# A change to a kernel

A Trainium2 kernel in raw Bass. Each change is traced through the code before it is run; then its result is given, and at the end why.

## The inputs

From the reference program:

~~~python
kernel_name = 'mk_decoder_preln_d2_seqx_r4_db0a2b'
~~~

The reference program's inputs, by name, type and shape:

~~~text
x: float32 [16, 112, 256]
ctx_1024: float32 [16, 375, 256]
mask_Bx1xSxS2_if1: int32 [16, 1, 112, 375]
mask_Bx1xSxS2_bk0: bool [16, 1, 112, 375]
L0_attn_qkv_w: float32 [3072, 256]
L0_attn_z_w: float32 [1024, 256]
L0_attn_b_w: float32 [8, 256]
L0_attn_a_w: float32 [8, 256]
L0_attn_conv_w: float32 [3072, 1, 4]
L0_attn_dt_bias: float32 [8]
L0_attn_A_log: float32 [8]
L0_attn_norm_w: float32 [128]
L0_attn_out_w: float32 [256, 1024]
L0_xattn_Wv: float32 [256, 256]
L0_xattn_Wk: float32 [256, 256]
L0_xattn_Wq: float32 [256, 256]
L0_xattn_Wo: float32 [256, 256]
L0_xattn_bo: float32 [256]
L0_ffn_gate_w: float32 [8, 256]
L0_ffn_gate_b: float32 [8]
L0_ffn_expert_w: float32 [8, 256, 256]
L0_ffn_expert_b: float32 [8, 256]
L1_attn_Wq: float32 [256, 256]
L1_attn_Wk: float32 [256, 256]
L1_attn_Wv: float32 [256, 256]
L1_xattn_Wq: float32 [256, 256]
L1_xattn_bq: float32 [256]
L1_xattn_Wk: float32 [256, 256]
L1_xattn_bk: float32 [256]
L1_xattn_Wv: float32 [256, 256]
L1_xattn_bv: float32 [256]
L1_xattn_Wo: float32 [256, 256]
L1_xattn_bo: float32 [256]
L1_ffn_w1_w: float32 [1024, 256]
L1_ffn_w1_s: float32 [1024]
L1_ffn_w2_w: float32 [1024, 256]
L1_ffn_w2_s: float32 [1024]
L1_ffn_h1_w: float32 [1024, 1024]
L1_ffn_h1_s: float32 [1024]
L1_ffn_h2_w: float32 [1024, 1024]
L1_ffn_h2_s: float32 [1024]
L1_ffn_w3_w: float32 [256, 1024]
L1_ffn_w3_s: float32 [256]
~~~

## The kernel

This version passes the check below. Parts that the changes do not touch are left out, as marked.

~~~python
from contextlib import ExitStack
import numpy as np
import concourse.bass as bass
from concourse import mybir
F32 = mybir.dt.float32
BF16 = mybir.dt.bfloat16
I32 = mybir.dt.int32
U8 = mybir.dt.uint8
ACT = mybir.ActivationFunctionType
ALU = mybir.AluOpType
AXX = mybir.AxisListType.X
B, T, D = 16, 112, 256
S2 = 375
KD = D // 128
G = 4
GT = G * T
NG = B // G
HEADS, DK = 8, 128
TAPS = 4
XH, XD = 16, 16
CK = 125
NC = S2 // CK
EXPERTS = 8
HID = 1024
HT = HID // 128
QT = HT // 2
# ... lines 27 to 32 stand in the diff
PAIRS = T // PAIR
HALF = BLOCK // 2
NEAR, MID, FAR = PAIR, 2 * PAIR, 3 * PAIR
AHEAD = 8
RINGS = 9
SMALL_DONE = 2 * HALF + 2
UNITS = HEADS * NG
ALL = B * HEADS
LN_GDN, LN_MOE, LN_ATTN, LN_FFN = 0, 4, 8, 12
SIGNALS = """
w_first kq_w0 kq_w1 vz_w0 vz_w1 w_moe w_x1 w_ffn x_in0 x_in1 x_in2 x_in3 c_ident c_ba c_gdn setup_dve setup_act setup_pool out_done hidden_w0 hidden_w1
ln ln_rstd xn lnT lnT_act lnT_dve
ba ba_in soft_plus gates
zeros proj_kq tap_kq conv_kq proj_vz tap_v conv_v cum_ps cum_w cum_in0 cum_in1 logs kk tanh sz gamma gam kq N0 QG vtok W0
# ... lines 47 to 53 stand in the diff
"""
def nth(unit, per, n=0):
    return unit * per + n + 1
class Box:
    pass
def p3(ap):
# ... lines 60 to 64 left out
def heads_of(ap):
    return ap.rearrange("p (h t) -> p h t", h=XH)
def memory(nc, ctx):
    k = Box()
    def sb(name, shape, dt=F32):
        return ctx.enter_context(nc.sbuf_tensor(name, shape, dt))
    k.x = sb("x", [T, B, D])
    k.ident = sb("ident", [128, 128])
# ... lines 73 to 84 left out
    k.gdn_out_w = sb("gdn_out_w", [128, HEADS, D])
    k.xw = [{n: sb(f"x{n}{l}", [128, KD, D]) for n in ("q", "k", "v", "o")} for l in range(2)]
    k.xb_row = [sb(f"xo_bias{l}", [128, D]) for l in range(2)]
    k.xb_col = sb("xb_col", [128, 3, KD])
    k.q_keep = sb("q_keep", [128, 4])
    k.k_keep = sb("k_keep", [128, 4])
    k.k_bias = sb("k_bias", [128, 4])
# ... lines 92 to 98 stand in the diff
    k.expert_b = sb("expert_b", [EXPERTS, D])
    k.attn_w = sb("attn_w", [128, KD, 3 * D])
    k.w12 = sb("w12", [128, 2, KD, HID])
    k.hw = [sb(f"h{n}_w", [128, HT, HID]) for n in (1, 2)]
    k.w3 = sb("w3", [128, HT, D])
    k.hid_s = sb("hid_s", [128, 4, HT])
    k.w3_s = sb("w3_s", [T, D])
# ... lines 106 to 109 left out
    k.xn = sb("xn", [T, G, D])
    k.xT = sb("xT", [128, KD, GT])
    k.big_a = sb("big_a", [128, HT, GT])
    k.big_b = sb("big_b", [128, HT, GT])
    k.silu = sb("silu", [128, 2, GT])
    k.small = sb("small", [T, 16, G * EXPERTS])
    k.soft = sb("soft", [128, G, T])
    mixed = sb("mixed", [128, GT])
    k.soft_max = sb("soft_max", [T, 4, G])
    k.ps = ctx.enter_context(nc.psum_tensor("ps", [128, 8, 512], F32))
# ... lines 120 to 124 left out
    k.On = k.xn[:, 0:2, :].rearrange("p a b -> p (a b)")
# ... lines 126 to 175 left out
    k.PTx = [room(NC * T, 0) for _ in range(8)]
    k.even = late[96:128, taken[0] - 8 * NC * T:taken[0]]
    k.mask_W = [room(NC * T, 0, I32, CK) for _ in range(2)]
    k.Kx = [room(2 * KD * S2, 1).rearrange("p (z k t) -> p z k t", z=2, k=KD)]
    k.Vx = [room(NC * XH * 32, 1).rearrange("p (c h d) -> p c h d", c=NC, h=XH) for _ in range(2)]
    k.Kx.append(room(2 * KD * S2, 1).rearrange("p (z k t) -> p z k t", z=2, k=KD))
# ... lines 182 to 190 stand in the diff
    k.PTs = k.big_a[0:T, 4, :]
    def cut(ap, n, words):
        return [ap[:, i * words:(i + 1) * words] for i in range(n)]
    flat_kq = kq_w[:, :, :].rearrange("p a b -> p (a b)")
    silu = k.silu[:, :, :].rearrange("p a b -> p (a b)")
# ... lines 196 to 215 left out
        ins = dve.bn_stats(k.stats[:, j, :], k.x[:, first + j, :])
# ... lines 217 to 219 left out
        ins = dve.bn_aggr(k.mean_var[:, j, :], k.stats[:, j, :])
# ... lines 221 to 226 left out
        ins = dve.tensor_scalar(k.xn[:, j, :], k.x[:, first + j, :], k.mean_var[:, j, 0:1], k.rstd[:, j:j + 1],
                                ALU.subtract, ALU.mult)
# ... lines 229 to 238 left out
        ins = pe.transpose(k.ps[:, bank, j * T:(j + 1) * T], k.xn[:, j, c * 128:(c + 1) * 128], k.ident[0:T, 0:T])
    ins.then_inc(s["lnT"], 1)
def ln_copy(eng, k, s, n, c, bank, dst, done):
    eng.wait_ge(s["lnT"], nth(n, KD, c))
    if done == "lnT_act":
        eng.activation(dst, k.ps[:, bank, 0:GT], ACT.Copy).then_inc(s[done], 1)
    else:
        eng.tensor_copy(dst, k.ps[:, bank, 0:GT]).then_inc(s[done], 1)
# ... lines 247 to 265 left out
        ins = dve.bn_stats(stats[:, q, :], k.x[:, q, :])
# ... lines 267 to 269 left out
        ins = dve.bn_aggr(mean_var[:, q, :], stats[:, q, :])
# ... lines 271 to 281 left out
        ins = dve.tensor_scalar(start_xn(k, g)[:, j, :], k.x[:, q, :], mean_var[:, q, 0:1], rstd[:, q:q + 1],
                                ALU.subtract, ALU.mult)
# ... lines 284 to 291 left out
def start_dve_gate_out(dve, k, s):
# ... lines 293 to 297 left out
    dve.scalar_tensor_tensor(k.gate_rows[:, 1], t2.rearrange("p s h -> p h s"), -1.0,
                             k.decay[:, :].unsqueeze(2).to_broadcast([T, HEADS, B]), ALU.mult, ALU.mult).then_inc(s["gates"], 1)
def start_dve_bias(dve, k, s):
# ... lines 301 to 303 left out
    dve.scalar_tensor_tensor(k.gate_rows[:, 0], bb.rearrange("p s h -> p h s"), -1.0,
                             k.ps[0:T, 6, 0:ALL].rearrange("p (h s) -> p h s", h=HEADS), ALU.mult, ALU.subtract).then_inc(s["gates"], 1)
# ... lines 306 to 310 left out
def start_act_cum(act, k, s):
    act.wait_ge(s["cum_ps"], 1)
    act.activation(k.cum_rows, k.ps[0:ALL, 5, 0:T], ACT.Copy).then_inc(s["setup_act"], 1)
# ... lines 314 to 320 left out
def start_pe_turn(pe, k, s, g):
    pe.wait_ge(s["xn"], g + 1)
    if g >= 2:
        pe.wait_ge(s["lnT_act"], g - 1)
        pe.wait_ge(s["lnT_dve"], g - 1)
# ... lines 326 to 329 left out
def start_pe_gates(pe, k, s, g):
    if g == 0:
        pe.wait_ge(s["c_ba"], 48)
    pe.wait_ge(s["lnT_act"], g + 1)
    pe.wait_ge(s["lnT_dve"], g + 1)
# ... lines 335 to 340 left out
def start_act_copy(act, k, s, g):
    for c, done in enumerate(("lnT_act", "lnT_dve")):
        act.wait_ge(s["lnT"], nth(g, KD, c))
        act.activation(k.gdn_xT[:, g, c, :], k.ps[:, turn_banks(g)[c], 0:GT], ACT.Copy).then_inc(s[done], 1)
def start_act_soft_plus(act, k, s):
# ... lines 346 to 352 left out
    act.activation(t1, t1, ACT.Ln, bias=1.0).then_inc(s["soft_plus"], 1)
    act.wait_ge(s["soft_plus"], 3)
    act.activation(bb, bb, ACT.Ln, bias=1.0).then_inc(s["soft_plus"], 1)
# ... lines 356 to 376 left out
def invert_half_row(dve, k, s, h, t):
# ... lines 378 to 385 left out
    else:
        dve.wait_ge(s["tri"], first)
        tmp = k.tri_tmp[:, 0:2 * t * t].rearrange("p (e c m) -> p e c m", e=2, c=t)
        dve.tensor_tensor(tmp, N[:, :, 0:t, t].unsqueeze(2).to_broadcast([128, 2, t, t]), inverse[:, :, 0:t, 0:t],
                          ALU.mult).then_inc(s["tri"], 1)
        dve.wait_ge(s["tri"], first + 1)
        dve.tensor_reduce(inverse[:, :, 0:t, t], tmp, AXX, ALU.add).then_inc(s["tri"], 1)
def join_halves(dve, k, s, h, part):
    first = SMALL_DONE * h + 2 * HALF - 3 + 2 * part
    N = k.NI[:, 0:BLOCK * BLOCK].rearrange("p (m t) -> p t m", m=BLOCK)
# ... lines 396 to 399 left out
    if part == 0:
        rows, cols, to = inverse[:, 0:HALF, 0:HALF], N[:, HALF:, 0:HALF], between
    else:
        rows, cols, to = between, inverse[:, HALF:, HALF:].rearrange("p n t -> p t n"), inverse[:, 0:HALF, HALF:]
    dve.wait_ge(s["tri"], first)
    dve.tensor_tensor(tmp, rows.unsqueeze(2).to_broadcast(shape), cols.unsqueeze(1).to_broadcast(shape), ALU.mult).then_inc(s["tri"], 1)
# ... lines 406 to 411 left out
def join(eng, k, s, h, part):
# ... lines 413 to 416 left out
    def product(rows, cols):
        eng.tensor_tensor(tmp, halves(rows).unsqueeze(2).to_broadcast([128, HALF, BLOCK, BLOCK]),
                          cols.rearrange("p (a b) -> p a b", a=BLOCK).unsqueeze(1).to_broadcast([128, HALF, BLOCK, BLOCK]),
                          ALU.mult).then_inc(s["pair"], 1)
# ... lines 421 to 437 left out
def gdn_pe(pe, k, s):
    ps = k.ps
# ... lines 440 to 467 left out
    def values(f, slot):
# ... lines 469 to 474 left out
        elif slot == 8:
            if is_late(f - 1):
                pe.wait_ge(s["N0"], UNITS)
                pe.wait_ge(s["sz"], f)
            elif f >= 2:
                pe.wait_ge(s["gdn_x"], f - 1)
# ... lines 481 to 486 left out
    def solve(u, part):
        h, g = u // NG, u % NG
        M, R = k.M[u % 2], k.R[u % 2]
        if part == "M":
            pe.wait_ge(s["N0"], u + 1)
            pe.wait_ge(s[f"dn_in{h % 2}"], 192 * (h // 2 + 1))
            if is_late(u):
                pe.wait_ge(s["QG"], UNITS)
# ... lines 495 to 527 left out
    def out_of(u):
        pe.wait_ge(s["R_sum"], u + 1)
        pe.wait_ge(s["W0"], u + 1)
        if u:
            pe.wait_ge(s["On"], u)
# ... lines 533 to 536 left out
    def tail(u, slot):
        if slot == 2:
            pe.wait_ge(s["On"], u + 1)
            pe.wait_ge(s["sz"], min(u + 2, UNITS))
            if is_late(u):
                pe.wait_ge(s["gdn_x"], u)
# ... lines 543 to 545 left out
        elif slot == 4:
            pe.wait_ge(s["gated"], u + 1)
            if u:
                pe.wait_ge(s["gdn_x"], u)
# ... lines 550 to 611 left out
    for u in range(UNITS - AHEAD, UNITS):
# ... lines 613 to 620 left out
        else:
            pe.wait_ge(s["sz"], UNITS)
# ... lines 623 to 639 left out
def gdn_act(act, k, s):
    ps = k.ps
    def keys(a, slot):
# ... lines 643 to 645 left out
        if slot == 0:
            act.wait_ge(s["proj_kq"], 2 * a + 1)
            act.activation(kT, ps[:, k_bank, 0:GT], ACT.Copy, scale=k.taps[:, h, 1, TAPS - 1:TAPS]).then_inc(s["tap_kq"], 1)
        elif slot == 2:
            act.wait_ge(s["proj_kq"], 2 * a + 2)
            act.activation(qT, ps[:, q_bank, 0:GT], ACT.Copy, scale=k.taps[:, h, 0, TAPS - 1:TAPS]).then_inc(s["tap_kq"], 1)
# ... lines 652 to 656 left out
    def values(f, slot):
        h = f // NG
        if slot == 6:
            act.wait_ge(s["proj_vz"], 2 * f + 1)
            act.activation(k.vT, ps[:, 3, 0:GT], ACT.Copy, scale=k.taps[:, h, 2, TAPS - 1:TAPS]).then_inc(s["tap_v"], 1)
        elif slot == 8:
            act.wait_ge(s["proj_vz"], 2 * f + 2)
            act.activation(k.zT, ps[:, gate_z_bank(f), 0:GT], ACT.Tanh, scale=0.5).then_inc(s["tanh"], 1)
        elif slot == 13:
# ... lines 666 to 668 left out
            act.activation(k.W0[f % 2], ps[0:T, 3, 0:G * DK], ACT.Copy).then_inc(s["W0"], 1)
    def solve(u, part):
        if part == "R":
# ... lines 672 to 674 left out
            act.activation(k.R[u % 2], p3(ps[0:T, 7, 0:GT]), ACT.Copy).then_inc(s["R"], 1)
        elif part == "A":
# ... lines 677 to 679 left out
            act.activation(k.A[0:FAR], four(ps[0:FAR, 5, 0:G * FAR])[:, :, NEAR:], ACT.Copy).then_inc(s["A"], 1)
    def squares(u):
        act.wait_ge(s["O"], u + 1)
        for j in range(G):
            ins = act.activation(k.On[:, j * DK:(j + 1) * DK], ps[0:T, 6, j * DK:(j + 1) * DK], ACT.Square, scale=DK ** -0.5,
                                 accum_out=k.var_eps[:, j:j + 1])
        ins.then_inc(s["squares"], 1)
    def scale_out(u):
# ... lines 688 to 690 left out
        ins.then_inc(s["On"], 1)
# ... lines 692 to 749 left out
def gdn_dve(dve, k, s):
    ps = k.ps
    def other_taps(h, n, bank, dst, tapped, done, at):
        dve.wait_ge(s[tapped[0]], tapped[1])
        for i in range(1, TAPS):
            dve.scalar_tensor_tensor(p3(dst)[:, :, i:], p3(ps[:, bank, 0:GT])[:, :, 0:T - i],
                                     k.taps[:, h, n, TAPS - 1 - i:TAPS - i], p3(dst)[:, :, i:], ALU.mult, ALU.add).then_inc(s[done], 1)
            if i < TAPS - 1:
                dve.wait_ge(s[done], at + i)
    def keys(a, slot):
# ... lines 760 to 766 left out
        elif slot == 4:
# ... lines 768 to 773 left out
            dve.tensor_tensor(p3(k.N0[a % RINGS]), p3(ps[0:T, k_bank, 0:GT]), k.gam[a % 2], ALU.mult).then_inc(s["N0"], 1)
        elif slot == 10:
# ... lines 776 to 779 left out
            dve.tensor_tensor(p3(k.QG[a % RINGS]), p3(ps[0:T, q_bank, 0:GT]), k.gam[a % 2], ALU.mult).then_inc(s["QG"], 1)
    def values(f, slot):
# ... lines 782 to 784 left out
        elif slot == 9:
# ... lines 786 to 788 left out
            dve.scalar_tensor_tensor(k.sz[f % 2], k.zT, 1.0, ps[:, gate_z_bank(f), 0:GT], ALU.add, ALU.mult).then_inc(s["sz"], 1)
    def solve(u, part):
        y_ps = four(ps[0:FAR, 5, 0:G * FAR])
        if part == "M":
# ... lines 793 to 795 left out
            dve.tensor_tensor(k.M[u % 2], four(ps[0:T, matrix_bank(u), 0:G * FAR]),
                              k.off_blocks[:, 0:FAR].unsqueeze(1).to_broadcast([T, G, FAR]), ALU.mult).then_inc(s["M"], 1)
# ... lines 798 to 806 left out
    def tail(u, slot):
        g = u % NG
        if slot == 3:
            dve.wait_ge(s["oT"], u + 1)
            if u == 0:
                dve.wait_ge(s["setup_dve"], 1)
            dve.scalar_tensor_tensor(k.oT, ps[:, 4, 0:GT], k.norm_w[:, 0:1], k.sz[u % 2], ALU.mult, ALU.mult).then_inc(s["gated"], 1)
        elif slot == 5:
# ... lines 815 to 820 left out
            ins.then_inc(s["gdn_x"], 1)
    def rows(h, ts):
# ... lines 823 to 837 left out
    for a in range(1, AHEAD + 1):
# ... lines 839 to 855 left out
        if a == 2:
            dve.tensor_scalar(k.norm_w[:, :], k.norm_w[:, :], -0.5, None, ALU.mult).then_inc(s["setup_dve"], 1)
# ... lines 858 to 913 left out
    for slot in (3, 5):
        if slot == 5:
            dve.memset(k.even, EVEN).then_inc(s["setup_dve"], 1)
            mask_weights(dve, k, s, 0, 0)
        tail(UNITS - 1, slot)
def gdn_pool(pool, k, s):
    def logs(a):
# ... lines 921 to 925 left out
        pool.tensor_tensor(cum, cum, k.gate_rows[:, 0, h, G * g:G * g + G].unsqueeze(2).to_broadcast([T, G, T]), ALU.add).then_inc(s["logs"], 1)
        pool.wait_ge(s["logs"], 2 * a + 1)
        pool.tensor_scalar(cum, cum, 0.0, None, ALU.min).then_inc(s["logs"], 1)
    def gammas(a):
# ... lines 930 to 932 left out
        pool.tensor_tensor(k.gam[a % 2], p3(k.gamma), k.minus_upto[:, :].unsqueeze(1).to_broadcast([T, G, T]), ALU.mult).then_inc(s["gam"], 1)
    def root(u):
        pool.wait_ge(s["squares"], u + 1)
# ... lines 936 to 970 left out
def gdn_sp(sp, k, s, a):
    def cumulative(unit):
# ... lines 973 to 977 left out
        sp.dma_start(k.cum[unit % 2], k.cum_d[h, G * g:G * g + G].unsqueeze(0).to_broadcast([T, G, T])).then_inc(s[f"cum_in{unit % 2}"], 16)
# ... lines 979 to 1033 left out
    def weights(name, h):
# ... lines 1035 to 1039 left out
    for u in range(-AHEAD, UNITS):
# ... lines 1041 to 1058 left out
        if is_unit(f) and f % NG == 0 and 1 <= f // NG < HEADS - 1:
            sp.wait_ge(s["proj_vz"], 2 * f)
            weights("vz", f // NG + 1)
# ... lines 1062 to 1070 left out
QUADS = 4
RING = 8
POOL_BANKS = 6
LN_NEXT = (LN_MOE, LN_FFN)
def is_sequence(c):
    return 0 <= c < B
def quad_at(step):
    return step // QUADS, step % QUADS
def score_bank(Q, r):
# ... lines 1080 to 1085 stand in the diff
    n = l * B + seq
    sp.dma_start(k.ctx[n % 2][:, :, 0:S2], a["ctxT"][seq]).then_inc(s[f"ctx{n % 2}"], 16)
    if n >= 2:
        sp.wait_ge(s["mask"], n - 1)
    sp.dma_start(k.mask_raw[l][n % 2], a[f"mask{l}"][seq]).then_inc(s[f"mask_in{n % 2}"], 16)
    if n >= 2:
        sp.wait_ge(s["mask_W"], n - 1)
    sp.dma_start(k.maskT_raw[l][n % 2], a[f"maskT{l}"][seq]).then_inc(s[f"mask_in{n % 2}"], 16)
def cross_sp(sp, k, s, a, l):
    base = l * B
    if l == 0:
        sp.wait_ge(s["proj_kq"], 2 * UNITS)
        sp.wait_ge(s["proj_vz"], 2 * UNITS)
        cross_in_sp(sp, k, s, a, 0, 0)
        sp.wait_ge(s["O"], UNITS)
# ... lines 1101 to 1103 left out
    for seq in range(2 if l == 0 else 0, B):
        sp.wait_ge(s["v_proj"], base + seq - 1)
        cross_in_sp(sp, k, s, a, l, seq)
def cross_head_pe(pe, k, s, l, part):
    ps, w, n = k.ps, k.xw[l], l * B
# ... lines 1109 to 1134 left out
def cross_head_act(act, k, s, l, part):
# ... lines 1136 to 1145 left out
    elif part == 2:
        act.activation(k.Vx[n % 2][0:CK + 1, 2, :, 0:XD], heads_of(k.ps[0:CK + 1, HEAD_V, KD * T:KD * T + D]), ACT.Copy).then_inc(s["V"], 1)
# ... lines 1148 to 1151 left out
def cross_norm_act(act, k, s, l, seq, bank):
    n = l * B + seq
    act.wait_ge(s["xnT"], n + 1)
    act.activation(k.xT[:, :, 0:T], k.ps[:, bank, 0:KD * T].rearrange("p (k t) -> p k t", k=KD), ACT.Copy).then_inc(s["xT"], 1)
def cross_keys_act(act, k, s, l, seq, m, bank):
    n = l * B + seq
    act.wait_ge(s["k_proj"], 2 * n + m + 1)
    if n >= 2:
        act.wait_ge(s["ST"], XH * (n - 1))
    for z in range(2):
        bias = k.k_bias[:, 2 * m + z:2 * m + z + 1] if l else k.k_keep[:, 2 + z:3 + z]
        act.activation(k.Kx[n % 2][:, z, m, :], k.ps[:, bank, 0:S2], ACT.Identity, scale=k.k_keep[:, z:z + 1],
                       bias=bias).then_inc(s["k_sb"], 1)
def cross_queries_act(act, k, s, l, seq, bank):
    n = l * B + seq
    act.wait_ge(s["q_proj"], n + 1)
    if n >= 2:
        act.wait_ge(s["S"], XH * (n - 1))
        act.wait_ge(s["qx"], QUADS * (n - 1))
    for z in range(2):
# ... lines 1172 to 1175 left out
        else:
            for m in range(KD):
                ins = act.activation(k.Qz[n % 2][:, z, m, :], k.ps[:, bank, m * T:(m + 1) * T], ACT.Identity, scale=keep,
                                     bias=k.q_bias[:, 2 * m + z:2 * m + z + 1])
    ins.then_inc(s["qz"], 1)
def cross_head_dve(dve, k, s, l, part):
    if part == 0 and l == 0:
        dve.wait_ge(s["w_first"], W_FIRST)
        dve.wait_ge(s["gdn_x"], UNITS - NG + 1)
        cross_norm_dve(dve, k, s, 0, 0, 0)
        dve.wait_ge(s["R_ps"], UNITS)
        dve.wait_ge(s["proj_vz"], 2 * UNITS)
        dve.memset(k.neg_max, 0.0)
        for p in range(2):
            dve.memset(k.Vx[p][96:, :, :, XD:], float(S2)).then_inc(s["setup_dve"], 1)
            dve.wait_ge(s["setup_dve"], 2 + p)
            ins = dve.memset(k.Vx[p][0:CK, :, :, XD:], 1.0)
        ins.then_inc(s["setup_dve"], 1)
        dve.wait_ge(s["setup_dve"], 4)
# ... lines 1195 to 1210 left out
def mask_weights(dve, k, s, l, seq):
    n = l * B + seq
    dve.wait_ge(s[f"mask_in{n % 2}"], 32 * (n // 2 + 1))
    if n >= 2:
        dve.wait_ge(s["weights"], 3 * QUADS * (n - 1))
        dve.wait_ge(s["weights0"], QUADS * (n - 1))
# ... lines 1217 to 1220 left out
def cross_norm_dve(dve, k, s, l, seq, part):
# ... lines 1222 to 1230 left out
    else:
# ... lines 1232 to 1234 left out
        dve.tensor_scalar(k.c_xn, k.x[:, seq, :], k.mean_var[:, 0, 0:1], k.c_rstd[:, :], ALU.subtract, ALU.mult).then_inc(s["c_xn"], 1)
# ... lines 1236 to 1239 left out
def cross_pe(pe, k, s, l):
    ps, w, base = k.ps, k.xw[l], l * B
    last = QUADS * (base + B) - 1
    def scores(seq, q):
        n, m, z = base + seq, q // 2, q % 2
        Q = 4 * n + q
        if q == 0:
            pe.wait_ge(s["k_sb"], 4 * n + 2)
            pe.wait_ge(s["qz"], n + 1)
            if n == B:
                pe.wait_ge(s["V"], 2 * n + 1)
        elif q == 1:
            pe.wait_ge(s["V"], 2 * n + 1)
            if n == B:
                pe.wait_ge(s["attn_x"], 2 * NG)
        elif q == 2:
            pe.wait_ge(s["k_sb"], 4 * n + 4)
        if seq == 0 and q == 1:
            pe.wait_ge(s["k_sb"], 4 * n + 4)
        for r in range(4):
            if Q == 0 and r == 1:
                pe.wait_ge(s["k_sb"], 4)
            if r < 2 and Q:
                pe.wait_ge(s["max"], 4 * Q - 1 + r)
            elif r >= 2 and Q >= 2:
                pe.wait_ge(s["exp"], 4 * Q - 9 + r)
            rows = slice(32 * r, 32 * r + 32)
            pe.matmul(ps[0:T, score_bank(Q, r), 0:S2], k.Qz[n % 2][rows, z, m, :], k.Kx[n % 2][rows, z, m, :],
                      start=True, stop=True).then_inc(s["S"], 1)
    def maxima(seq, q):
        Q = 4 * (base + seq) + q
        pe.wait_ge(s["max"], 4 * Q + 4)
        if Q:
            pe.wait_ge(s["exp"], 4 * Q - 1)
        pe.transpose(ps[:, turned_bank(Q, 0), NC * T:(NC + 1) * T], k.neg_max[:, q % 2, :], k.ident[0:T, 0:T]).then_inc(s["max_T"], 1)
    def turned(seq, q):
# ... lines 1276 to 1278 left out
        if Q:
            pe.wait_ge(s["exp"], 4 * Q)
        if Q < last:
            pe.wait_ge(s["max"], 4 * Q + 6)
        for c in range(NC):
            for r in range(4):
                rows = slice(32 * r, 32 * r + 32)
                ins = pe.matmul(ps[0:CK, turned_bank(Q, r), c * T:(c + 1) * T], k.Kx[n % 2][rows, z, m, c * CK:(c + 1) * CK],
                                k.Qx[Q % 2][rows, :], start=True, stop=True)
                if c == NC - 1:
                    ins.then_inc(s["ST"], 1)
    def apply(seq, q):
        n = base + seq
        Q = 4 * n + q
        pe.wait_ge(s["weights0"], Q + 1)
        pe.wait_ge(s["weights"], 3 * (Q + 1))
# ... lines 1295 to 1319 stand in the diff
        ins.then_inc(s["k_proj"], 1)
    def norm_turn(seq):
        n = base + seq
        pe.wait_ge(s["V"], 2 * n)
        pe.wait_ge(s["c_xn"], n + 1)
        for c in range(KD):
            ins = pe.transpose(ps[:, 7, c * T:(c + 1) * T], k.c_xn[:, c * 128:(c + 1) * 128], k.ident[0:T, 0:T])
        ins.then_inc(s["xnT"], 1)
    def values(n, c, at):
        rows = CK + c // 2
        for i in range(KD):
            ins = pe.matmul(ps[0:rows, 7, at:at + D], k.ctx[n % 2][:, i, c * CK:c * CK + rows],
                            w["v"][:, i, :], start=(i == 0), stop=(i == KD - 1))
        return ins
    def queries(seq):
        n = base + seq
# ... lines 1336 to 1342 left out
    def values_01(seq):
        n = base + seq
        if seq:
            pe.wait_ge(s["k_sb"], 4 * n + 4)
            if seq >= 2:
                pe.wait_ge(s["c_x"], n - 1)
            values(n, 0, 0)
        values(n, 1, D).then_inc(s["v_proj"], 1)
    def values_first():
        if l == 0:
            pe.wait_ge(s["gdn_x"], UNITS)
# ... lines 1354 to 1391 stand in the diff
        n = base + seq
        if q == 0 and is_sequence(seq):
            keys(seq, 1)
        elif q == 1 and is_sequence(seq):
            values_01(seq)
        elif q == 2 and is_sequence(seq + 1):
            queries(seq + 1)
        elif q == 3 and is_sequence(seq + 1):
            keys(seq + 1, 0)
        elif (seq, q) == (B - 1, 2):
# ... lines 1402 to 1408 stand in the diff
            gating_pe(pe, k, s, 0, 4)
    def late(seq, q):
        n = base + seq
        if q == 0 and is_sequence(seq - 2):
# ... lines 1413 to 1424 stand in the diff
        ago, a_q = quad_at(step - 2)
        if step == 1:
            values_first()
        if is_sequence(seq):
            scores(seq, q)
        if is_sequence(before):
            maxima(before, b_q)
        if step:
            early(seq, q)
        if is_sequence(before):
            turned(before, b_q)
        if (seq, q) == (B, 1):
            pe.wait_ge(s["exp"], (l + 1) * B * XH)
            if l == 0:
                expert_pe(pe, k, s, 0, 0)
            else:
                pe.wait_ge(s["w_ffn"], 64)
                pe.wait_ge(s["lnT_dve"], LN_FFN + KD)
# ... lines 1443 to 1463 left out
def cross_act(act, k, s, l):
    ps, base = k.ps, l * B
    def weights(seq, q, r):
        Q = 4 * (base + seq) + q
        act.wait_ge(s["ST"], 4 * Q + r + 1)
        if Q == 0 and r == 0:
            act.wait_ge(s["setup_dve"], 5)
        if Q >= 2:
            act.wait_ge(s["PV"], Q - 1)
        act.activation(k.PTx[(4 * Q + r) % RING][0:CK], ps[0:CK, turned_bank(Q, r), 0:NC * T], ACT.Exp).then_inc(s["exp"], 1)
    def queries(seq):
        n = base + seq
        cross_queries_act(act, k, s, l, seq, 7)
        if n >= 2:
            act.wait_ge(s["PV"], 4 * (n - 1))
        act.activation(k.Vx[n % 2][0:CK + 1, 2, :, 0:XD], heads_of(ps[0:CK + 1, 7, KD * T:KD * T + D]), ACT.Copy).then_inc(s["V"], 1)
    def values_01(seq):
        n = base + seq
        act.wait_ge(s["v_proj"], n + 1)
        act.activation(k.Vx[n % 2][0:CK, 0:2, :, 0:XD], ps[0:CK, 7, :].rearrange("p (c h d) -> p c h d", c=2, h=XH),
                       ACT.Copy).then_inc(s["V"], 1)
    def middle(seq, q):
# ... lines 1486 to 1503 stand in the diff
        n = base + seq
        if q == 0 and seq and is_sequence(seq):
            cross_keys_act(act, k, s, l, seq, 1, 7)
        elif q == 1 and is_sequence(seq):
            values_01(seq)
        elif l and (seq, q) == (B, 1):
# ... lines 1510 to 1520 stand in the diff
                gating_act(act, k, s, 0, 3)
            elif l == 0 and seq == B:
                gating_act(act, k, s, 0, 11)
            elif l and seq == B:
                ffn_act_gate(act, k, s, 0, 1)
        elif q == 3 and is_sequence(seq + 1):
            cross_keys_act(act, k, s, l, seq + 1, 0, 7)
        if is_sequence(before):
            for r in range(3):
                weights(before, b_q, r)
        middle(seq, q)
        if is_sequence(before):
            weights(before, b_q, 3)
        if l == 0 and (seq, q) == (B, 0):
            gating_act(act, k, s, 0, 9)
def cross_dve(dve, k, s, l):
    ps, base = k.ps, l * B
    def maximum(seq, q, r):
# ... lines 1539 to 1547 left out
        at = 32 * r + (XD if q % 2 == 0 else 0)
        dve.tensor_tensor_reduce(k.masked[r % 2], ps[0:T, score_bank(Q, r), 0:S2], k.mask_add[n % 2], -1.0, 3.0e38, ALU.add, ALU.min,
                                 k.neg_max[:, q % 2, at:at + 1]).then_inc(s["max"], 1)
    def less_maximum(seq, q):
        n, m, z = base + seq, q // 2, q % 2
# ... lines 1553 to 1556 left out
        dve.tensor_tensor(k.Qx[Q % 2], k.Qz[n % 2][:, z, m, :], ps[:, turned_bank(Q, 0), NC * T:(NC + 1) * T], ALU.add).then_inc(s["qx"], 1)
    def weights(seq, q):
        n = base + seq
        Q = 4 * n + q
        if q == 0:
            dve.wait_ge(s["mask_W"], n + 1)
# ... lines 1563 to 1578 stand in the diff
        dve.wait_ge(s["x_bias"], n + 1)
        dve.tensor_tensor(k.x[:, seq, :], k.x[:, seq, :], ps[0:T, 7, 0:D], ALU.add).then_inc(s["c_x"], 1)
    for step in range((B + 1) * QUADS + 1):
        seq, q = quad_at(step)
        before, b_q = quad_at(step - 1)
# ... lines 1584 to 1602 stand in the diff
            cross_norm_dve(dve, k, s, l, seq + 1, 1)
        if is_sequence(seq):
            maximum(seq, q, 3)
        if step == 0:
            cross_norm_dve(dve, k, s, l, 1, 0)
        if q == 1 and is_sequence(seq + 1):
            context_sum(dve, k, s, base + seq + 1)
        elif q == 2 and is_sequence(seq + 1):
# ... lines 1611 to 1645 left out
def cross_pool(pool, k, s, l):
    base = l * B
    def weights(seq, q, r):
# ... lines 1649 to 1652 left out
        pool.wait_ge(s["exp"], 4 * Q + r + 1)
        P = k.PTx[(4 * Q + r) % RING][0:CK]
        pool.tensor_tensor(P.bitcast(I32), P.bitcast(I32), k.mask_W[n % 2], ALU.mult).then_inc(s["weights"], 1)
    def mask(seq):
        n = base + seq
        pool.wait_ge(s[f"mask_in{n % 2}"], 32 * (n // 2 + 1))
        if n >= 2:
            pool.wait_ge(s["max"], XH * (n - 1))
        pool.tensor_scalar(k.mask_add[n % 2], k.mask_raw[l][n % 2], 0.0, NEG, ALU.is_equal, ALU.mult).then_inc(s["mask"], 1)
    def add_bias(seq):
        pool.wait_ge(s["c_xn"], base + seq + 1)
        pool.tensor_tensor(k.x[:, seq, :], k.x[:, seq, :], k.xb_row[l][0:T, :], ALU.add).then_inc(s["x_bias"], 1)
    mask(0)
    add_bias(0)
    for step in range((B + 1) * QUADS + 1):
        seq, q = quad_at(step)
        before, b_q = quad_at(step - 1)
# ... lines 1670 to 1689 left out
def gating_pe(pe, k, s, g, piece):
    ps, xT = k.ps, k.moe_xT[g % 2]
    if piece == 3:
        ln_pe(pe, k, s, LN_MOE + g, 6)
    elif piece == 4:
        pe.wait_ge(s["lnT_act"], LN_MOE + g + 1)
        pe.wait_ge(s["lnT_dve"], LN_MOE + g + 1)
# ... lines 1697 to 1710 left out
    elif piece == 12:
# ... lines 1712 to 1715 left out
        ins.then_inc(s["bias"], 1)
def expert_pe(pe, k, s, g, n):
    ps, j, e, bank = k.ps, n // 4, 2 * (n % 4), n % 4
# ... lines 1719 to 1721 left out
        ins = pe.matmul(ps[0:T, bank, :], k.moe_xT[g % 2][:, c, j * T:(j + 1) * T], k.expert_w[:, c, e * D:(e + 2) * D],
                        start=(c == 0), stop=(c == KD - 1))
    ins.then_inc(s["expert"], 1)
BEGUN = 4
def experts_pe(pe, k, s):
    pe.wait_ge(s["c_x"], B)
# ... lines 1728 to 1737 left out
def gating_act(act, k, s, g, piece):
# ... lines 1739 to 1746 left out
    elif piece == 11:
        act.wait_ge(s["gateT_ps"], g + 1)
        if g:
            act.wait_ge(s["bias"], g)
        act.activation(k.gateT, k.ps[0:EXPERTS, 5, 0:GT], ACT.Copy).then_inc(s["gateT"], 1)
def experts_act(act, k, s):
# ... lines 1753 to 1756 left out
    act.activation(k.attn_w[:, :, 0:D], two(k.ps[:, 5, :]), ACT.Copy).then_inc(s["fold"], 1)
    ln_copy(act, k, s, LN_ATTN, 0, 6, attn_xT(k, 0)[:, 0, :], "lnT_act")
def gating_dve(dve, k, s, g, piece):
    ps = k.ps
# ... lines 1761 to 1803 left out
    elif piece == 13:
        dve.wait_ge(s["bias"], g + 1)
# ... lines 1806 to 1809 left out
def expert_dve(dve, k, s, g, n):
    ps, j, e, bank = k.ps, n // 4, 2 * (n % 4), n % 4
# ... lines 1812 to 1814 left out
    for q in range(2):
        if 32 * g + 2 * n + q:
            dve.wait_ge(s["moe_x"], 32 * g + 2 * n + q)
        dve.scalar_tensor_tensor(xs, ps[0:T, bank, q * D:(q + 1) * D], small_tile(k, GATES[g % 2])[:, j, e + q:e + q + 1], xs,
                                 ALU.mult, ALU.add).then_inc(s["moe_x"], 1)
# ... lines 1820 to 1848 left out
def attention_pe(pe, k, s):
    ps, q_sb = k.ps, k.big_b
    def project_q(g):
        pe.wait_ge(s["lnT_act"], LN_ATTN + g + 1)
        pe.wait_ge(s["lnT_dve"], LN_ATTN + g + 1)
# ... lines 1854 to 1906 left out
def attention_act(act, k, s):
    ps, q_sb = k.ps, k.big_b
    def queries(g):
        for n in range(KD):
            act.wait_ge(s["qk"], nth(g, KD, n))
            act.activation(q_sb[:, n, :], ps[:, Q_BANKS[n], 0:GT], ACT.Copy, scale=1.0 / 16).then_inc(s["q_sb"], 1)
# ... lines 1913 to 1921 left out
    for g in range(NG):
# ... lines 1923 to 1934 left out
        act.activation(k.PTs, ps[0:T, 1, 0:GT], ACT.Copy).then_inc(s["A_PT"], 1)
# ... lines 1936 to 1939 left out
def attention_dve(dve, k, s):
    ps = k.ps
# ... lines 1942 to 1944 left out
    for g in range(NG):
# ... lines 1946 to 1951 left out
        dve.tensor_tensor(k.soft[0:T, :, :], p3(ps[0:T, 0, 0:GT]),
                          k.causal_neg[:, :].unsqueeze(1).to_broadcast([T, G, T]), ALU.add).then_inc(s["A_soft"], 1)
# ... lines 1954 to 1961 left out
        dve.reciprocal(tot, tot).then_inc(s["A_soft"], 1)
# ... lines 1963 to 1984 left out
def ffn_sp(sp, k, s, a, out):
    sp.wait_ge(s["PV"], 2 * B * QUADS)
# ... lines 1987 to 2002 left out
def ffn_act_gate(act, k, s, g, m):
# ... lines 2004 to 2006 left out
    act.activation(k.silu[:, m % 2, :], k.ps[:, 2 + m % 2, 0:GT], ACT.Silu, scale=k.hid_s[:, 0, m:m + 1]).then_inc(s["silu"], 1)
def ffn_dve_gate(dve, k, s, g, m):
    dve.wait_ge(s["silu"], nth(g, HT, m))
    dve.wait_ge(s["w12"], nth(g, 2 * HT, 2 * m + 1))
    dve.scalar_tensor_tensor(k.big_a[:, m, :], k.ps[:, 4 + m % 2, 0:GT], k.hid_s[:, 1, m:m + 1], k.silu[:, m % 2, :],
                             ALU.mult, ALU.mult).then_inc(s["h0"], 1)
# ... lines 2013 to 2034 left out
def weight_sums(eng, k, s, n, part):
# ... lines 2036 to 2039 left out
    if part == 3 and n == 0:
        eng.wait_ge(s["o_proj"], 2 * B)
# ... lines 2042 to 2070 left out
def ffn_pe(pe, k, s):
    ps = k.ps
# ... lines 2073 to 2085 left out
    def weights(q, p):
# ... lines 2087 to 2113 left out
    def layer_by_halves(q):
# ... lines 2115 to 2123 left out
        if n and g < NG - 1:
            if g == 0:
                pe.wait_ge(s["c_x"], 2 * B)
# ... lines 2127 to 2155 left out
    for g in range(NG):
        if g:
            pe.wait_ge(s["lnT_dve"], LN_FFN + KD * g + KD)
# ... lines 2159 to 2165 left out
        if g < NG - 1:
            pe.wait_ge(s["lnT_dve"], LN_FFN + KD * (g + 2))
# ... lines 2168 to 2173 left out
def ffn_act(act, k, s):
    ps = k.ps
    def gelu(dst, m, source, columns, scale):
        act.activation(dst[:, m, columns], source, ACT.Gelu, scale=scale[:, m:m + 1]).then_inc(s["gelu"], 1)
    def layer_by_halves(q):
        n = q % 2
        dst, scale = (k.big_b, k.big_a)[n], k.hid_s[:, 2 + n, :]
        def copy(m):
            act.wait_ge(s["h12"], product_done(q, 1, m))
            act.activation(first_product(k, q, m), ps[:, product_bank(1, m), FIRST_HALF], ACT.Copy).then_inc(s["gelu"], 1)
# ... lines 2184 to 2207 left out
def ffn_dve(dve, k, s):
    ps = k.ps
# ... lines 2210 to 2244 left out
    for g in range(NG):
# ... lines 2246 to 2274 left out
        for n, j in enumerate(RESULTS):
            dve.wait_ge(s["y_ps"], G * g + n + 1)
            dve.tensor_tensor(y[:, j, :], ps[0:T, 4 + j, 0:D], k.w3_s[:, :], ALU.mult).then_inc(s["y"], 1)
# ... lines 2278 to 2286 left out
def sync_program(sp, k, s, a, out):
# ... lines 2288 to 2291 left out
    sp.dma_start(k.ident[:, :], a["ident"]).then_inc(s["c_ident"], 16)
# ... lines 2293 to 2307 left out
    def cross_weights(l):
        for n in "qkvo":
            sp.dma_start(k.xw[l][n][:, :, :], a[f"x{l}_W{n}"]).then_inc(s[("w_first", "w_x1")[l]], 16)
# ... lines 2311 to 2316 left out
    sp.dma_start(k.xb_col[:, :, :], a["x1_bqkv"]).then_inc(s["w_x1"], 16)
# ... lines 2318 to 2364 left out
def lay_out(i):
    def c(v):
        return np.ascontiguousarray(v)
    def rows_of(w):
        return c(w.reshape(-1, 128, w.shape[-1]).transpose(1, 0, 2))
    def wide(v, n):
        return c(np.broadcast_to(v, (n, v.shape[-1])))
    def cols_of(v):
        return c(v.reshape(-1, 128).T)
# ... lines 2374 to 2381 left out
    a["ident"] = np.eye(128, dtype=f)
    a["upto"] = (t[:, None] <= t[None, :]).astype(f)
    a["off_blocks"] = (t[:, None] // PAIR > t[None, :] // PAIR).astype(f)
    a["block_eye"] = wide(np.eye(BLOCK, dtype=f).reshape(BLOCK * BLOCK), 128)
    a["minus_upto"] = np.where(t[:, None] <= t[None, :], f(-1), f(0))
    a["causal_neg"] = np.where(t[None, :] > t[:, None], f(NEG), f(0))
    a["rank"] = wide(np.tile(EXPERTS - np.arange(EXPERTS), G).astype(f), T)
    qkvz = np.concatenate([i["L0_attn_qkv_w"], i["L0_attn_z_w"]], 0)
# ... lines 2390 to 2392 left out
    a["ba_w"] = rows_of(c(np.concatenate([i["L0_attn_b_w"], i["L0_attn_a_w"]], 0).T))
    a["dt_bias"] = wide(i["L0_attn_dt_bias"], T)
    a["A_log"] = wide(i["L0_attn_A_log"], T)
    a["norm_w"] = c(i["L0_attn_norm_w"].reshape(128, 1))
    a["gdn_out_w"] = rows_of(c(i["L0_attn_out_w"].T))
# ... lines 2398 to 2410 stand in the diff
    a["expert_b"] = i["L0_ffn_expert_b"]
    a["attn_w"] = rows_of(np.concatenate([i["L1_attn_Wq"].T, i["L1_attn_Wk"].T, i["L1_attn_Wv"]], 1))
    a["w12"] = c(np.stack([rows_of(c(i["L1_ffn_w1_w"].T)), rows_of(c(i["L1_ffn_w2_w"].T))], 1))
    a["h1"] = rows_of(c(i["L1_ffn_h1_w"].T))
    a["h2"] = rows_of(c(i["L1_ffn_h2_w"].T))
    a["w3"] = rows_of(c(i["L1_ffn_w3_w"].T))
    a["hid_s"] = c(np.stack([cols_of(i[f"L1_ffn_{n}_s"]) for n in ("w1", "w2", "h1", "h2")], 1))
    a["w3_s"] = wide(i["L1_ffn_w3_s"], T)
    return {n: c(v) for n, v in a.items()}
def build(nc, shapes):
    a = {n: nc.dram_tensor(f"in_{n}", s, mybir.dt.from_np(d), kind="ExternalInput").ap() for n, (s, d) in shapes.items()}
    out = nc.dram_tensor("out", (NG, G, T, D), F32, kind="ExternalOutput").ap()
    decoder(nc, a, out)
def kernel(**inputs):
    import concourse.bacc as bacc
    from concourse.bass_utils import run_bass_kernel_spmd
    arrays = lay_out({n: np.asarray(v) for n, v in inputs.items()})
# ... lines 2428 to 2432 left out
~~~

## The check

Each version is built for the chip and then run in the instruction-level simulator with its race detector on. The run must end, and the outputs must be finite and agree with the reference within bounds. A version can fail by a data race, a semaphore race, a deadlock, NaN or inf, wrong values, a read of memory that it has not written, or a refusal by the build. The simulator fills memory that was never written with NaN and refuses most reads of bytes that still belong to an earlier tile.

## Change 1, to the kernel above

~~~diff
--- before.py
+++ after.py
@@ -27,6 +27,7 @@
 NT = GT // 2
 NEG = -1.0e30
 EVEN = 1.0e-30
+SQUARE = 32
 W_FIRST = 16 * 11
 BLOCK = 14
 PAIR = 2 * BLOCK
@@ -47,7 +48,7 @@
 nd_w0 nd_w1 ni_in c_in tri td_w pair_in pair off_w dn_in0 dn_in1 M_ps M R_ps R Y1 A Y2 less Y3 R_sum O squares o_var o_rstd On oT gated out gdn_x
 ctx0 ctx1 ctx_sum mask_in0 mask_in1 k_bias
 c_ln c_rstd c_xn k_proj k_sb xnT xT q_proj qz v_proj V mask mask_W S max max_T qx ST
-exp weights0 weights PV oa c_oT inv on x_bias onT_ps onT o_proj c_x
+exp weights0 weights PV o_tok inv on x_bias on_raw onT o_proj c_x
 logits route ex gateT_ps gateT bias bias_x expert moe_x
 fold qk q_sb v_ps v_sb A_S A_soft A_P A_PT_ps A_PT A_PV attn_x
 w12 silu h0 h12 combined mixed gelu y_ps y ffn_x
@@ -92,7 +93,7 @@
     k.q_bias = sb("q_bias", [128, 4])
     k.c_var = sb("c_var", [T, 1])
     k.c_rstd = sb("c_rstd", [T, 1])
-    k.inv = sb("inv", [T, XH])[:, :]
+    k.inv = sb("inv", [128, XH])[:, :]
     k.gate_w = sb("gate_w", [128, KD, EXPERTS])
     k.gate_b = sb("gate_b", [T, EXPERTS])
     k.expert_w = sb("expert_w", [128, KD, EXPERTS * D])
@@ -182,9 +183,9 @@
     k.ctx = [t.rearrange("p (k t) -> p k t", k=KD) for t in (kq_w[:, :, :].rearrange("p a b -> p (a b)")[:, 0:KD * (S2 + 1)],
                                                              room(KD * (S2 + 1), 1))]
     k.c_xn = k.xn[:, 2, :]
-    k.oa = k.big_b[:, 0, :]
-    k.on = k.big_b[0:T, 1, 0:D]
-    k.onT = k.big_b[:, 2, 0:KD * T]
+    turned = k.big_b[:, 0:2, :].rearrange("p a b -> p (a b)")
+    k.o_tok, k.on = turned[:, 0:XH * SQUARE], turned[:, XH * SQUARE:XH * SQUARE + XH * XD]
+    k.onT, k.on_raw = k.big_b[:, 2, 0:KD * 4 * SQUARE], k.big_b[:, 3, 0:KD * 4 * SQUARE]
     k.gateT = k.big_a[0:EXPERTS, 0, :]
     k.moe_xT = [k.big_a[:, 5:7, :], k.big_a[:, 1:3, :]]
     k.v_attn = k.big_a[0:T, 0:3, :].rearrange("p a b -> p (a b)")[:, 0:G * D].rearrange("p (g d) -> p g d", g=G)
@@ -1080,6 +1081,8 @@
     return (8 * Q + r) % POOL_BANKS
 def turned_bank(Q, r):
     return (8 * Q + 12 + r) % POOL_BANKS
+def squares(ap, n):
+    return ap.rearrange("p (n b t) -> p b n t", n=n, t=SQUARE)
 HEAD_K, HEAD_Q, HEAD_V = 2, 3, 5
 HEAD_K2 = (1, 7)
 def cross_in_sp(sp, k, s, a, l, seq):
@@ -1295,25 +1298,23 @@
         if q == 0:
             pe.wait_ge(s["V"], 2 * (n + 1))
             if n:
-                pe.wait_ge(s["oa"], n)
+                pe.wait_ge(s["o_tok"], n)
+            else:
+                pe.wait_ge(s["setup_dve"], 6)
         for c in range(NC):
             rows = CK + c // 2
             for r in range(4):
-                ins = pe.matmul(ps[32 * r:32 * r + 32, 6, q * T:(q + 1) * T], k.Vx[n % 2][0:rows, c, 4 * q + r, :],
+                ins = pe.matmul(ps[32 * r:32 * r + 32, 6, q * 128:q * 128 + T], k.Vx[n % 2][0:rows, c, 4 * q + r, :],
                                 k.PTx[(4 * Q + r) % RING][0:rows, c * T:(c + 1) * T], start=(c == 0), stop=(c == NC - 1))
         ins.then_inc(s["PV"], 1)
     def keys(seq, m):
         n = base + seq
         if m and seq:
             pe.wait_ge(s["k_sb"], 4 * n + 2)
-            if seq >= 2:
-                pe.wait_ge(s["onT"], n - 1)
         elif not m:
             pe.wait_ge(s[f"ctx{n % 2}"], 16 * (n // 2 + 1))
             pe.wait_ge(s["qz"], n + 1)
             pe.wait_ge(s["V"], 2 * n + 1)
-            if seq >= 2:
-                pe.wait_ge(s["on"], n - 1)
         for c in range(KD):
             ins = pe.matmul(ps[:, 7, 0:S2], w["k"][:, c, m * 128:(m + 1) * 128], k.ctx[n % 2][:, c, 0:S2],
                             start=(c == 0), stop=(c == KD - 1))
@@ -1354,38 +1355,17 @@
         else:
             pe.wait_ge(s["k_sb"], 4 * B + 4)
         values(base, 0, 0)
-    def output_turn(seq):
-        n = base + seq
-        pe.wait_ge(s["oa"], n + 1)
-        if is_sequence(seq + 2):
-            pe.wait_ge(s["qz"], n + 3)
-            pe.wait_ge(s["V"], 2 * n + 5)
-        elif is_sequence(seq + 1):
-            pe.wait_ge(s["V"], 2 * n + 4)
-            if l == 0:
-                pe.wait_ge(s["lnT_act"], LN_MOE + 1)
-            else:
-                pe.wait_ge(s["lnT_dve"], LN_FFN + 1)
-        else:
-            pe.wait_ge(s["c_x"], n)
-        for i in range(QUADS):
-            ins = pe.transpose(ps[0:T, 7, i * 128:(i + 1) * 128], k.oa[:, i * T:(i + 1) * T], k.ident[:, :])
-        ins.then_inc(s["c_oT"], 1)
-    def output_back(seq):
-        n = base + seq
-        pe.wait_ge(s["on"], n + 1)
-        if seq == B - 2:
-            pe.wait_ge(s["lnT_dve"], (LN_MOE + 1, LN_FFN + KD)[l])
-        for c in range(KD):
-            ins = pe.transpose(ps[:, 7, c * T:(c + 1) * T], k.on[:, c * 128:(c + 1) * 128], k.ident[0:T, 0:T])
-        ins.then_inc(s["onT_ps"], 1)
     def output(seq):
         n = base + seq
         pe.wait_ge(s["onT"], n + 1)
         if is_sequence(seq + 2):
             pe.wait_ge(s["k_sb"], 4 * n + 12)
+        elif is_sequence(seq + 1):
+            pe.wait_ge(s["lnT_dve"], (LN_MOE + 1, LN_FFN + KD)[l])
+        else:
+            pe.wait_ge(s["c_x"], n)
         for c in range(KD):
-            ins = pe.matmul(ps[0:T, 7, 0:D], k.onT[:, c * T:(c + 1) * T], w["o"][:, c, :],
+            ins = pe.matmul(ps[0:T, 7, 0:D], k.onT[:, c * 128:c * 128 + T], w["o"][:, c, :],
                             start=(c == 0), stop=(c == KD - 1))
         ins.then_inc(s["o_proj"], 1)
     def early(seq, q):
@@ -1402,7 +1382,10 @@
             pe.wait_ge(s["V"], 2 * (n + 1))
             ln_pe_half(pe, k, s, LN_NEXT[l], 0, 7)
         elif (seq, q) == (B - 1, 3):
-            pe.wait_ge(s["on"], n)
+            if l == 0:
+                pe.wait_ge(s["lnT_act"], LN_MOE + 1)
+            else:
+                pe.wait_ge(s["lnT_dve"], LN_FFN + 1)
             ln_pe_half(pe, k, s, LN_NEXT[l], 1, 7)
         elif l == 0 and (seq, q) == (B, 0):
             pe.wait_ge(s["w_moe"], 64)
@@ -1413,12 +1396,6 @@
             output(seq - 2)
         elif q == 1 and is_sequence(seq + 1):
             norm_turn(seq + 1)
-        elif q == 2 and is_sequence(seq - 1):
-            output_turn(seq - 1)
-        elif q == 3 and is_sequence(seq - 1):
-            if is_sequence(seq + 1):
-                pe.wait_ge(s["k_sb"], 4 * n + 6)
-            output_back(seq - 1)
     for step in range((B + 1) * QUADS + 1):
         seq, q = quad_at(step)
         before, b_q = quad_at(step - 1)
@@ -1486,18 +1463,12 @@
         n = base + seq
         if q == 1 and is_sequence(seq + 1):
             cross_norm_act(act, k, s, l, seq + 1, 7)
-        elif q == 3:
-            if is_sequence(seq - 1):
-                act.wait_ge(s["onT_ps"], n)
-                if n >= 2:
-                    act.wait_ge(s["o_proj"], n - 1)
-                if l == 0:
-                    ins = act.activation(k.onT, ps[:, 7, 0:KD * T], ACT.Copy)
-                else:
-                    for c in range(KD):
-                        ins = act.activation(k.onT[:, c * T:(c + 1) * T], ps[:, 7, c * T:(c + 1) * T], ACT.Identity,
-                                             bias=k.xb_col[:, 2, c:c + 1])
-                ins.then_inc(s["onT"], 1)
+        elif l and q == 3 and is_sequence(seq - 1):
+            act.wait_ge(s["on_raw"], seq)
+            act.wait_ge(s["o_proj"], n - 1)
+            for c in range(KD):
+                ins = act.activation(k.onT[:, c * 128:c * 128 + T], k.on_raw[:, c * 128:c * 128 + T], ACT.Identity, bias=k.xb_col[:, 2, c:c + 1])
+            ins.then_inc(s["onT"], 1)
     for step in range((B + 1) * QUADS + 1):
         seq, q = quad_at(step)
         before, b_q = quad_at(step - 1)
@@ -1510,11 +1481,6 @@
             act.wait_ge(s["w_ffn"], 64)
             ffn_act_gate(act, k, s, 0, 0)
         elif q == 2:
-            if is_sequence(seq - 1):
-                act.wait_ge(s["PV"], 4 * n)
-                if n >= 2:
-                    act.wait_ge(s["c_oT"], n - 1)
-                act.activation(k.oa, ps[:, 6, 0:GT], ACT.Copy).then_inc(s["oa"], 1)
             if is_sequence(seq + 1):
                 queries(seq + 1)
             elif l == 0 and seq == B - 1:
@@ -1563,16 +1529,28 @@
         dve.wait_ge(s["exp"], 4 * Q + 4)
         P = k.PTx[(4 * Q + 3) % RING][0:CK]
         dve.tensor_tensor(P, P, k.mask_W[n % 2], ALU.min).then_inc(s["weights0"], 1)
+    def tokens(seq):
+        n = base + seq
+        dve.wait_ge(s["PV"], 4 * (n + 1))
+        dve.transpose(k.o_tok, squares(ps[:, 6, :], QUADS)).then_inc(s["o_tok"], 1)
     def normalize(seq):
         n = base + seq
-        o_ps = heads_of(ps[0:T, 7, :])
-        dve.wait_ge(s["c_oT"], n + 1)
-        dve.reciprocal(k.inv, o_ps[:, :, XD]).then_inc(s["inv"], 1)
+        o_tok = k.o_tok.rearrange("p (h c) -> p h c", h=XH)
+        dve.wait_ge(s["o_tok"], n + 1)
+        dve.reciprocal(k.inv, o_tok[:, :, XD]).then_inc(s["inv"], 1)
         dve.wait_ge(s["inv"], n + 1)
-        if n:
-            dve.wait_ge(s["onT_ps"], n)
-        dve.tensor_tensor(heads_of(k.on), o_ps[:, :, 0:XD], k.inv.unsqueeze(2).to_broadcast([T, XH, XD]),
-                          ALU.mult).then_inc(s["on"], 1)
+        dve.tensor_tensor(heads_of(k.on), o_tok[:, :, 0:XD], k.inv.unsqueeze(2).to_broadcast([128, XH, XD]), ALU.mult).then_inc(s["on"], 1)
+    def channels(seq):
+        n = base + seq
+        dve.wait_ge(s["on"], n + 1)
+        if l == 0:
+            if seq:
+                dve.wait_ge(s["o_proj"], n)
+            dve.transpose(squares(k.onT, KD), k.on).then_inc(s["onT"], 1)
+        else:
+            if seq:
+                dve.wait_ge(s["onT"], n)
+            dve.transpose(squares(k.on_raw, KD), k.on).then_inc(s["on_raw"], 1)
     def add_output(seq):
         n = base + seq
         dve.wait_ge(s["o_proj"], n + 1)
@@ -1584,19 +1562,27 @@
         ago, a_q = quad_at(step - 2)
         if q == 1 and is_sequence(seq - 2) and seq < B:
             add_output(seq - 2)
-        if q == 3 and is_sequence(seq - 1):
-            normalize(seq - 1)
+        if step == 0 and l == 0:
+            dve.wait_ge(s["On"], UNITS)
+            dve.wait_ge(s["gdn_x"], UNITS)
+            dve.memset(ps[:, 6, :].rearrange("p (q t) -> p q t", q=QUADS)[:, :, T:], 1.0).then_inc(s["setup_dve"], 1)
         if is_sequence(before):
             less_maximum(before, b_q)
         if is_sequence(seq):
             maximum(seq, q, 0)
             maximum(seq, q, 1)
+        if q == 2 and is_sequence(seq - 1):
+            tokens(seq - 1)
+        if q == 3 and is_sequence(seq - 1):
+            channels(seq - 1)
         if is_sequence(ago):
             weights(ago, a_q)
         if l and (seq, q) in ((B - 1, 2), (B - 1, 3)):
             ln_copy(dve, k, s, LN_FFN, q - 2, 7, k.xT[:, q - 2, :], "lnT_dve")
         if is_sequence(seq):
             maximum(seq, q, 2)
+        if q == 2 and is_sequence(seq - 1):
+            normalize(seq - 1)
         if q == 0 and seq and is_sequence(seq + 1):
             cross_norm_dve(dve, k, s, l, seq + 1, 0)
         if q == 1 and is_sequence(seq + 1):
@@ -2398,13 +2384,13 @@
     quads = np.arange(D).reshape(KD, 4, 2, XD).transpose(0, 2, 1, 3).reshape(D)
     for n in "qkvo":
         for l, w in enumerate((i[f"L0_xattn_W{n}"].T, i[f"L1_xattn_W{n}"])):
-            a[f"x{l}_W{n}"] = rows_of(c(w[:, quads] if n == "v" else w[quads] if n == "o" else w))
+            a[f"x{l}_W{n}"] = rows_of(c(w[:, quads] if n == "v" else w))
     a["x0_bo"] = wide(i["L0_xattn_bo"], 128)
     a["x1_bo"] = wide(i["L1_xattn_bo"], 128)
     other = (np.arange(128) // XD) % 2
     a["q_keep"] = np.stack([other == 0, other == 1] * 2, 1).astype(f) * np.array([1 / 16, 1 / 16, 1 / 4, 1 / 4], f)
     a["k_keep"] = np.stack([other == 0, other == 1, np.arange(128) % 32 == XD, np.arange(128) % 32 == 0], 1).astype(f)
-    a["x1_bqkv"] = c(np.stack([cols_of(i["L1_xattn_bq"]), cols_of(i["L1_xattn_bk"]), cols_of(i["L1_xattn_bv"][quads])], 1))
+    a["x1_bqkv"] = c(np.stack([cols_of(i["L1_xattn_bq"]), cols_of(i["L1_xattn_bk"]), cols_of(i["L1_xattn_bv"])], 1))
     a["gate_w"] = rows_of(c(i["L0_ffn_gate_w"].T))
     a["gate_b"] = wide(i["L0_ffn_gate_b"], T)
     a["expert_w"] = rows_of(c(i["L0_ffn_expert_w"].transpose(1, 0, 2).reshape(D, EXPERTS * D)))
~~~

### Trace

1. The hunks, in order.
- `SQUARE = 32` is added. Signals `oa`, `c_oT`, `onT_ps` go; `o_tok`, `on_raw` come.
- `k.inv` grows to 128 partitions.
- `k.oa/on/onT` in `big_b` become `o_tok` (512 words), `on` (256), `onT` row 2 and `on_raw` row 3.
- `squares(ap, n)` is a new view.
- `apply` writes bank 6 at `q*128`, and waits for `o_tok` or for `setup_dve` 6.
- `keys` loses its `onT` and `on` waits. `output_turn` and `output_back` go, and `output` takes new waits and a 128 stride.
- `ln_pe_half(...,1,7)` gets an lnT wait.
- ACT loses the `oa` copy and the l=0 `onT` copy; at l=1 it adds the bias from `on_raw`.
- DVE gains `tokens`, `channels` and a bank 6 memset; `normalize` now reads SBUF.
- The host stops permuting Wo and bv.

2. Sizes. `big_b` rows hold GT = 448 words. Two rows give 896, and 512 + 256 = 768 fits. `KD*4*SQUARE` = 256 ≤ 448 for rows 2 and 3. Bank 6 ends at 3·128+112 = 496 ≤ 512.

3. First transpose. `squares(ps[:, 6, :], 4)` has n=4, b=4, t=32, order (b, n, t). The Trainium skill's VectorE page says the engine transposes independent 32×32 blocks. So partition 32r+ch, block (b,n), column t goes to partition 32r+t, block (b,n), column ch. `o_tok` viewed as 16 groups of 32 has group 4b+n, with its denominator at column XD=16. `Vx[..., XD:]` holds ones and the correction row, so columns 16–31 are denominators. `reciprocal` gives [128,16] and the multiply gives [128,16,16]; the shapes agree.

4. Second transpose. `on` has 256 columns (b, n, d); the 32-wide block j is 2b + n//2, with inner index 16(n%2)+d. The destination `squares(k.onT, 2)` runs (b, n', t), so the value lands at partition 32r+16(n%2)+d, column 128n'+32b+t. The token is 32b+t, the chunk is n'. Is the channel order natural? V's `quads` sends slot (k,z,r,d) to channel 128k+32r+16z+d, with q=2k+z. That equals chunk k, partition 32r+16z+d. Hence unpermuted `w` for "o" and unpermuted bv are right, and `k.onT[:, c*128:c*128+T]` reads tokens 0–111.

5. Padding. Tokens 112–127 come from columns 112–127 of each 128-wide group. At l=0 the memset of `[:, :, T:]` writes them on all 128 partitions, so nothing unwritten is read. At l=1 they hold the memset value or later finite PE output. Could a zero give inf? Only in pad groups (b=3, t≥16), which neither `output` nor the ACT bias reads. Bank 6 later takes 448 columns of normalised rows (`ln_pe(..., 6)`), unlikely to be exactly zero. The last writer before l=1 is not printed.

6. `setup_dve` count: norm_w gives 1, the Vx memsets 2, 3, 4 (`wait_ge(2 + p)`, then 4), `k.even` 5 (ACT waits for 5), and the new memset 6. PE waits 6 at n=0. The memset waits `On` UNITS, so ACT has read O from bank 6, and `gdn_x` UNITS. Score banks are 0–5 and values use 7. Lines of the cross head are left out; its named banks are 1, 2, 3, 5, 7.

7. Bank 6 handover. `apply(s,0)` waits `o_tok` ≥ n, which is tokens(s-1). tokens(s-1) waits PV 4n at DVE step (s,2). For s=1 that is PV 4, all four quads. Does this lock? The apply for quad (0,3) precedes step (1,2)'s apply, and its weights came at DVE step (1,1). In step (1,2) PE's `turned` needs max 4Q+6, which is maximum r=0,1, issued before `tokens`. It closes. At the end, tokens(15) runs at (16,2). Experts wait `c_x` B, which follows through `onT` and `o_proj`.

8. Same-engine data. `normalize` waits `o_tok` n+1 before reading, then `inv` n+1; `channels` waits `on` n+1. Overwrite of `o_tok` by tokens(s) follows channels(s-1), which waited for the reading multiply. The same wait covers `inv`. Overwrite of `on` by normalize(s) at (s+1,2) follows `add_output(s-1)` at (s+1,1), whose `o_proj` wait implies PE saw `onT`, so channels(s-1) was complete. For the last sequence the add lies in unprinted lines.

9. `onT` and `on_raw`. At l=0 channels(s) waits `o_proj` n, so output(s-1) has been read. At l=1 ACT handles seq-1 with `on_raw` ≥ seq: seq=1 needs 1, given by channels(0); seq=16 needs 16. `o_proj` ≥ n-1 is 16 for seq=1, all of layer 0; for seq=2 it is 17, output(0) of layer 1, issued at PE (2,0). channels(s) waits `onT` n, ACT's read for s-1. The cycle question: ACT middle (s,3) needs DVE channels (s,3), which needs ACT middle (s-1,3). No loop arises, since the `exp` counts behind `less_maximum` and score rows 0 and 1, which DVE passes before `channels`, come from ACT's step (s,2) or earlier, ahead of its middle (s,3).

10. Bank 7 with its transposes removed. Steady order is keys(s,1), output(s-2), values_01(s), norm_turn(s+1), queries(s+1), keys(s+1,0).
- Removed waits: `onT` and `on` in `keys` guarded reads of bank 7 that no longer exist.
- keys(·,1) keeps k_sb 4n+2, and keys(·,0) keeps qz and V.
- output(s-2) waits k_sb 4s+4, after keys(s,1).
- values_01(s) waits c_x n-1, the add of s-2.
- norm_turn(s+1) waits V 2n.

11. Tail of a layer. ln half 0 at (15,2) is copied, then half 1 at (15,3) waits lnT_act 5 or lnT_dve 13. Half 1 is copied with lnT_dve 5 or 14, for which output(14) waits at (16,0). output(15), at step (17,0), waits c_x 15 (l=0) or 31, the add of 14. The waits once held by `output_turn` are thus replaced.

12. Operands and legality. VectorE may read one fp32 tensor from PSUM, and block transposes of 32 divide 128 and 512. The 2-D versus 4-D operand shapes of `dve.transpose` might meet a builder check; the Trainium skill does not say. The memset is a 4-byte write to PSUM. ACT copies in l=1 stay in SBUF.

13. `big_b` reuse. Rows 0–1 served attention as `q_sb`, read by PE. tokens waits PV, later in PE order, which with in-order matmul completion puts those reads before it. Row 3 is written only after that too. Other users of row 3 are not printed.

14. Weighing: no printed line shows a fault. The riskiest new access is the full bank 6 read in `tokens`, closed by `wait_ge(s["PV"], 4*(n+1))`, the setup memset and the `o_tok` wait in `apply`. The remaining doubt is the builder's view of transpose shapes and unprinted users. The forecast is a pass.

Verdict before the run: it passes the check (chance of passing: 77 in 100).

### Result

The version passed the check. It also gave the right result on a Trainium2 chip.

## Why change 1 passed

A near version produced NaN or inf:

~~~text
NonfiniteError: inv has 4096 nonfinite elements, 12.5%
~~~

From that version to this one:

~~~diff
--- before.py
+++ after.py
@@ -1566,5 +1566,5 @@
             dve.wait_ge(s["On"], UNITS)
             dve.wait_ge(s["gdn_x"], UNITS)
-            dve.memset(ps[:, 6, :].rearrange("p (q t) -> p q t", q=QUADS)[:, :, T:], 0.0).then_inc(s["setup_dve"], 1)
+            dve.memset(ps[:, 6, :].rearrange("p (q t) -> p q t", q=QUADS)[:, :, T:], 1.0).then_inc(s["setup_dve"], 1)
         if is_sequence(before):
             less_maximum(before, b_q)
~~~

The easiest place to break is padding. `apply` writes only `q * 128:q * 128 + T`, so columns 112–127 of each 128-wide group of bank 6 get no matmul output, yet `tokens` transposes all 512 columns. The code then runs `dve.reciprocal(k.inv, o_tok[:, :, XD])` on 128 partitions, pad tokens included. The line that keeps this right is the memset of `[:, :, T:]` to 1.0, which PE awaits through `setup_dve` 6. In the first layer it gives every pad denominator a written, nonzero value; it is not repeated for the second layer, where bank 6 may have been rewritten.

The near version differs only in filling 0.0. The pad tokens are t = 16–31 of block b = 3: 4 × 16 = 64 partitions and 4 of the 16 groups, so 256 of the 2048 elements of `inv`, exactly the message's 12.5%. Its 4096 is 16 × 256: the multiply in `normalize` reads `k.inv` broadcast to `[128, XH, XD]`, each element XD = 16 times. The reciprocal of 0 is non-finite. `output` reads only tokens 0–111, so the pad values never enter the result, but the check refuses NaN or inf on the way. The rule comes from the code and the message. Real channels stay right because two 32×32 block transposes restore natural order, matching the unpermuted "o" weights and `bv`.

The trace in hindsight. The forecast was right. Step 5 decided it: it located the pad groups "b=3, t≥16" and asked whether a zero gives inf, which the near run answers. Step 14 names the setup memset but does not say that its value matters. The recounts hold: `setup_dve` 6, max 26 for `turned` in step (1,2), `lnT_dve` 13 and 14, `c_x` 15 and 31. The pass settles step 12's doubt about the operand shapes of `dve.transpose`. Steps 5, 6, 8 and 13 leaned partly on left-out lines: the last writer of bank 6 before the second layer, the cross head's banks, the last sequence's add, and other users of row 3. Step 5's "unlikely to be exactly zero" was a guess; no non-finite value appeared in the passing run.

To carry over. When a block transpose widens a tile past its valid columns, check that the pad is written and that its value survives every later operation; a zero fill fails if the pad reaches a reciprocal.
